# A change to a kernel

A Trainium2 kernel in raw Bass. Each change is traced through the code before it is run; then its result is given, and at the end why.

## The inputs

From the reference program:

~~~python
kernel_name = 'mk_seq_preln_d1_jaxref_r8_5cc6df'
_drawn_inputs = setup_inputs
def setup_inputs(seed: int=0):
    np.random.seed(seed)
    _w = jnp.asarray
    def _L0_attn_setup():
        import jax, jax.numpy as jnp
        import numpy as np
        HEADS = 16
        DIM_HEAD = 64
        ROT_DIM = 32
        SCALE = DIM_HEAD ** (-0.5)
        def _rope(x):
            n = x.shape[2]
            inv_freq = 1.0 / 10000.0 ** (jnp.arange(0, ROT_DIM, 2, dtype=jnp.float32) / ROT_DIM)
            ang = jnp.arange(n, dtype=jnp.float32)[:, None] * inv_freq[None, :]
            cos, sin = (jnp.cos(ang), jnp.sin(ang))
            x_rot, x_pass = (x[..., :ROT_DIM], x[..., ROT_DIM:])
            x1 = x_rot[..., 0::2]
            x2 = x_rot[..., 1::2]
            y1 = x1 * cos - x2 * sin
            y2 = x2 * cos + x1 * sin
            y = jnp.stack([y1, y2], axis=-1).reshape(x_rot.shape)
            return jnp.concatenate([y, x_pass], axis=-1)
        key = jax.random.key(seed)
        ks = jax.random.split(key, 5)
        b, n, d = (4, 256, 128)
        inner = HEADS * DIM_HEAD
        return {'queries': jax.random.normal(ks[0], (b, n, d), jnp.float32), 'Wq': jax.random.normal(ks[1], (d, inner), jnp.float32) * d ** (-0.5), 'Wkv': jax.random.normal(ks[2], (d, 2 * inner), jnp.float32) * d ** (-0.5), 'Wout': jax.random.normal(ks[3], (inner, d), jnp.float32) * inner ** (-0.5), 'bout': jnp.zeros((d,), jnp.float32)}
    _L0_attn_in = _L0_attn_setup()
    def _L0_ffn_setup():
        import jax, jax.numpy as jnp
        import numpy as np
        D_MODEL, D_FF, RANK = (128, 512, 32)
        B, S = (4, 512)
        key = jax.random.key(seed)
        ks = jax.random.split(key, 7)
        return {'x': jax.random.normal(ks[0], (B, S, D_MODEL), dtype=jnp.float32), 'U1': jax.random.normal(ks[1], (D_MODEL, RANK), dtype=jnp.float32) * 0.02, 'V1': jax.random.normal(ks[2], (RANK, D_FF), dtype=jnp.float32) * 0.02, 'b1': jnp.zeros((D_FF,), dtype=jnp.float32), 'U2': jax.random.normal(ks[3], (D_FF, RANK), dtype=jnp.float32) * 0.02, 'V2': jax.random.normal(ks[4], (RANK, D_MODEL), dtype=jnp.float32) * 0.02, 'b2': jnp.zeros((D_MODEL,), dtype=jnp.float32)}
    _L0_ffn_in = _L0_ffn_setup()
    _d = {'L0_attn_queries': _L0_attn_in['queries'], 'L0_attn_Wq': _L0_attn_in['Wq'], 'L0_attn_Wkv': _L0_attn_in['Wkv'], 'L0_attn_Wout': _L0_attn_in['Wout'], 'L0_attn_bout': _L0_attn_in['bout'], 'L0_ffn_U1': _L0_ffn_in['U1'], 'L0_ffn_V1': _L0_ffn_in['V1'], 'L0_ffn_b1': _L0_ffn_in['b1'], 'L0_ffn_U2': _L0_ffn_in['U2'], 'L0_ffn_V2': _L0_ffn_in['V2'], 'L0_ffn_b2': _L0_ffn_in['b2']}
    _x0 = _d['L0_attn_queries']
    _d['L0_attn_queries'] = jax.random.normal(jax.random.fold_in(jax.random.key(seed), 1), (4, 1024, 128), dtype=_x0.dtype)
    del _x0
    return _d
def setup_inputs(seed=0):
    import zlib
    import numpy as np
    out = dict(_drawn_inputs(seed))
    spreads = {'L0_attn_bout': (0.0, 0.1), 'L0_ffn_b1': (0.0, 0.8), 'L0_ffn_b2': (0.0, 0.336)}
    factors = {'L0_ffn_U1': 8.0, 'L0_ffn_V1': 8.0, 'L0_ffn_U2': 8.0, 'L0_ffn_V2': 8.0}
    for name, (base, spread) in spreads.items():
        noise = np.random.default_rng([zlib.crc32(name.encode()), seed]).standard_normal(out[name].shape)
        drawn = base * np.exp(spread * noise) if base else spread * noise
        out[name] = jnp.asarray(drawn.astype(out[name].dtype))
    for name, factor in factors.items():
        out[name] = (out[name] * factor).astype(out[name].dtype)
    return out
~~~

## The kernel

This version passes the check below. Parts that the changes do not touch are left out, as marked.

~~~python
from contextlib import ExitStack
import numpy as np
import concourse.bass as bass
from concourse import mybir
from concourse.alu_op_type import AluOpType as ALU
ACT = mybir.ActivationFunctionType
AX = mybir.AxisListType.X
F32, F16, BF16 = mybir.dt.float32, mybir.dt.float16, mybir.dt.bfloat16
B, N, D = 4, 1024, 128
HEADS, DH, ROT = 16, 64, 32
FF, RANK = 512, 32
P = 128
TILES = B * N // P
KT = N // P
GH = 4
GROUPS = B * HEADS // GH
GPB = HEADS // GH
QW = 256
SLOTS = GH * N // QW
VW = 2 * DH + 1
VP = VW + 1
WSCALE = 16.0
MSCALE = 4096.0
EXP_SCALE = DH ** -0.5 / (WSCALE * WSCALE)
EPS = 1e-5
UNITS = 16
HAND = 13 * 16
LEAD = 20
PROJ_AT = [(3, 3), (4, 0), (4, 1), (4, 3), (5, 0), (5, 1), (5, 3), (6, 0), (6, 1), (6, 3), (7, 0), (7, 3),
           (8, 0), (8, 1), (8, 3), (9, 0)]
PROJ = [(w, c, t) for w in "qk" for c in range(2) for t in ("rot", "swap", "pass")] + [("v", c, "v") for c in range(4)]
OUT_AT = {(4, 2): ("turn", 1, 0), (5, 2): ("turn", 1, 1), (6, 2): ("out", 1, 0), (7, 2): ("out", 1, 1),
          (12, 0): ("turn", 0, 0), (12, 2): ("turn", 0, 1), (13, 0): ("out", 0, 0), (13, 2): ("out", 0, 1)}
MAX_AT = [(3, 1), (7, 1), (11, 1), (15, 1)]
HAND_AT = {2: 3, 10: 0, 12: 1, 14: 2}
def tiles_of(first, last):
    out = []
    for k in range(SLOTS):
        for s in range(4):
            if (k, s) in PROJ_AT and not last:
                out.append((k, s, "proj", PROJ[PROJ_AT.index((k, s))]))
            if (k, s) in OUT_AT:
                kind, chunk, half = OUT_AT[k, s]
                if not (first and chunk == 1):
                    out.append((k, s, kind, (chunk, half)))
            if (k, s) in MAX_AT and not (last and k == SLOTS - 1):
                out += [(k, s, "max", (MAX_AT.index((k, s)), half)) for half in range(2)]
    return out
PRE_TILES = len(PROJ) + 2
FIRST_TILES = len(tiles_of(True, False))
MID_TILES = len(tiles_of(False, False))
assert PRE_TILES % 2 == 0 and FIRST_TILES % 2 == 0 and MID_TILES % 2 == 0
class Iteration:
    def __init__(self, i, first=False, last=False):
        self.i, self.first, self.last = i, first, last
        self.tiles = tiles_of(first, last)
        self.tile0 = PRE_TILES if first else PRE_TILES + FIRST_TILES + (i - 1) * MID_TILES
    def slot(self, k):
        return self.i * SLOTS + k
    def at(self, k, s):
        return [(n, t[2], t[3]) for n, t in enumerate(self.tiles) if t[:2] == (k, s)]
    def back(self, k, s, by):
        p = 4 * k + s - by
        return self.at(p // 4, p % 4) if p >= 0 else []
def build(nc, x_d, wq_d, wkv_d, wout_d, bout_d, u1_d, v1_d, b1_d, u2_d, v2_d, b2_d, rope_d, ident_d, out_d):
    with ExitStack() as ctx:
        def sb(name, shape, dt):
            return ctx.enter_context(nc.sbuf_tensor(name, shape, dt))
        def pb(name, shape, dt):
            return ctx.enter_context(nc.psum_tensor(name, shape, dt))
        def sem(name):
            return ctx.enter_context(nc.semaphore(name))
        X = sb("X", [P, TILES, D], F32)
        XT = sb("XT", [P, 2, B * N], F16)
        WQK = sb("WQK", [P, 2, 2, 3, HEADS * ROT], F16)
        WV = sb("WV", [P, 2, HEADS * DH], F16)
        WO = sb("WO", [P, HEADS * DH // P, D], F32)
        ROPE = sb("ROPE", [P, 2, N], F32)
        IDENT = sb("IDENT", [P, P], F32)
        IDENT16 = sb("IDENT16", [P, P], F16)
        BO = sb("BO", [P, D], F32)
# ... lines 82 to 86 left out
        U2 = sb("U2", [P, FF // P, RANK], F32)
        V2 = sb("V2", [RANK, D], F32)
        WRAW = sb("WRAW", [P, 3, HEADS * DH], F32)
        KHH = sb("KHH", [P, GH, N], F16)
        QHL = sb("QHL", [P, GH, N], F16)
        KL1 = sb("KL1", [P, GH, N], F16)
        QHM = sb("QHM", [P, GH, N], F16)
        V = sb("V", [P, GH, KT * VP], F16)
        KS = sb("KS", [P, 2, 2, N], F16)
        QS = sb("QS", [P, 2, 2, N], F16)
        VS = sb("VS", [P, GH, KT * VP], F16)
        T1 = sb("T1", [P, 512], F32)
        T2 = sb("T2", [P, 512], F32)
        YR = sb("YR", [P, 512], F32)
        PF = sb("PF", [P, 4, 1024], F32)
        PR = sb("PR", [P, 4, 1024], F16)
        OS = sb("OS", [P, 2, 2, VW], F32)
        ON = sb("ON", [P, 2, DH], F32)
        RS = sb("RS", [P, 2], F32)
        OG = sb("OG", [P, 2, KT, P], F32)
        OT = sb("OT", [P, N], F32)
        MX = sb("MX", [P, 2, UNITS], F32)
        MJ = sb("MJ", [P, KT], F32)
        MN = sb("MN", [P, KT], F16)
        ST = sb("ST", [P, TILES, 6], F32)
        MV = sb("MV", [P, TILES, 2], F32)
        VE = sb("VE", [P, TILES], F32)
        MINUS_HALF = sb("MINUS_HALF", [P, TILES], F32)
        RSTD = sb("RSTD", [P, TILES], F32)
        XN = PF[:, :, :].rearrange("p a (t d) -> p (a t) d", d=D)
        XT2 = KHH[:, :, :].bitcast(F32).rearrange("p a b -> p (a b)")
        PT2 = QHL[:, :, :].bitcast(F32).rearrange("p a b -> p (a b)")
        HG = KS[:, :, :, :].bitcast(F32).rearrange("p a b c -> p (a b c)")
        HG2 = QS[:, :, :, :].bitcast(F32).rearrange("p a b c -> p (a b c)")
        QT2 = KL1[:, :, :].bitcast(F32).rearrange("p a b -> p (a b)")
        S = [pb(f"S{n}", [P, 2, QW], F32) for n in range(2)]
        M = [pb(f"M{n}", [P, 512], F32) for n in range(2)]
        O = [pb(f"O{n}", [P, 2, 256], F32) for n in range(2)]
        T = [pb(f"TILE{n}", [P, 512], F32) for n in range(2)]
# ... lines 126 to 129 left out
        w_hi, w_lo, w_swap, set_up, bias_in = sem("w_hi"), sem("w_lo"), sem("w_swap"), sem("set_up"), sem("bias_in")
        tile_made = sem("tile_made")
        rot_read, rot_sum, rot_hi, rot_lo = sem("rot_read"), sem("rot_sum"), sem("rot_hi"), sem("rot_lo")
        pass_hi, pass_lo, v_hi, v_lo = sem("pass_hi"), sem("pass_lo"), sem("v_hi"), sem("v_lo")
        turned, added, max_row = sem("turned"), sem("added"), sem("max_row")
        handed = [sem(f"handed{h}") for h in range(GH)]
        unit_made, unit_max, joined, max_scaled = sem("unit_made"), sem("unit_max"), sem("joined"), sem("max_scaled")
        scored, exped, rest_made = sem("scored"), sem("exped"), sem("rest_made")
        pv_done, o_copied, o_sum, o_recip, normed = sem("pv_done"), sem("o_copied"), sem("o_sum"), sem("o_recip"), sem("normed")
        f_stats, f_aggr, f_xn = sem("f_stats"), sem("f_aggr"), sem("f_xn")
        f_turn, f_xt, f_p, f_pc, f_h, f_g, f_q, f_qc, f_y, f_out = (
            sem(f"f_{n}") for n in ("turn", "xt", "p", "pc", "h", "g", "q", "qc", "y", "out"))
        f_bias, stored = sem("f_bias"), sem("stored")
        half_set = sem("half_set")
        b1_turned, b1_copied = sem("b1_turned"), sem("b1_copied")
        def wait(e, s, value):
            if not (isinstance(value, int) and value <= 0):
                e.wait_ge(s, value)
        def freed(kind, args, it):
            if kind == "proj":
                w, c, t = args
                g = it.i + 1
                if t in ("rot", "swap"):
                    return rot_read, g * 8 + ("qk".index(w) * 2 + c) * 2 + (t == "swap") + 1
                if t == "pass":
                    return pass_lo, g * 4 + "qk".index(w) * 2 + c + 1
                return v_lo, g * 4 + c + 1
            if kind == "max":
                return max_row, (it.i * GH + 1 + args[0]) * 2 + args[1] + 1
            chunk, half = args
            nth = (it.i * 2 - chunk) * 2 + half + 1
            return (turned if kind == "turn" else added), nth
# ... lines 162 to 167 left out
        def proj_tile(e, args, g, bank):
            w, c, t = args
            gi, b = g % GPB, g // GPB
            if w == "v":
                for r in range(2):
                    rows = bass.ds(b * N + (2 * c + r) * P, P)
                    cols = bass.ds(gi * GH * DH, GH * DH)
                    for n, (xp, wp) in enumerate(((0, 0), (0, 1), (1, 0))):
                        mm = e.matmul(T[bank][:, r * 256:(r + 1) * 256], XT[:, xp, rows], WV[:, wp, cols],
                                      start=(n == 0), stop=(n == 2))
            else:
                rows, cols = bass.ds(b * N + c * 512, 512), bass.ds(gi * GH * ROT, GH * ROT)
                kind = ("rot", "swap", "pass").index(t)
                for n, (xp, wp) in enumerate(((0, 0), (0, 1), (1, 0))):
                    mm = e.matmul(T[bank][:, :], WQK[:, "qk".index(w), wp, kind, cols], XT[:, xp, rows],
                                  start=(n == 0), stop=(n == 2))
            mm.then_inc(tile_made, 1)
        def max_tile(e, head, half, bank):
            if half == 0:
                e.wait_ge(max_scaled, head + 1)
            for j in range(4):
                mm = e.matmul(T[bank][DH:DH + 1, j * P:(j + 1) * P], MN[:, half * 4 + j:half * 4 + j + 1],
                              IDENT16[:, :], start=True, stop=True)
            mm.then_inc(tile_made, 1)
        def turn_tile(e, chunk, half, bank):
            for j in range(4):
                mm = e.transpose(T[bank][:, j * P:(j + 1) * P], OG[:, chunk, half * 4 + j, :], IDENT[:, :])
            mm.then_inc(tile_made, 1)
        def out_tile(e, chunk, half, bank, pair):
            for j in range(4):
                q = half * 4 + j
                mm = e.matmul(T[bank][:, j * P:(j + 1) * P], OT[:, q * P:(q + 1) * P], WO[:, pair, :],
                              start=True, stop=True)
            mm.then_inc(tile_made, 1)
        def pe_tiles(e, it, k, s):
            for n, kind, args in it.at(k, s):
                (kind0, args0), it0 = before(it, n)
                e.wait_ge(*freed(kind0, args0, it0))
                bank = n % 2
                if kind == "proj":
                    proj_tile(e, args, it.i + 1, bank)
                elif kind == "max":
                    max_tile(e, it.i * GH + 1 + args[0], args[1], bank)
                elif kind == "turn":
                    chunk, half = args
                    e.wait_ge(normed, it.slot(8 if chunk == 0 else 0))
                    turn_tile(e, chunk, half, bank)
                else:
                    chunk, half = args
                    e.wait_ge(*freed("turn", (chunk, 1), it))
                    out_tile(e, chunk, half, bank, ((it.i - chunk) % GPB) * 2 + chunk)
        def pe_scores(e, it, k, s):
            n, h, quarter = it.slot(k), k // 4, k % 4
            if quarter == 0 and s == 0:
                e.wait_ge(max_row, (it.i * GH + h) * 2 + 2)
            wait(e, exped, 4 * n + s - 1)
            for kk in range(2):
                keys = slice((2 * s + kk) * P, (2 * s + kk + 1) * P)
                rows = slice(quarter * QW, (quarter + 1) * QW)
                e.matmul(S[s % 2][:, kk, :], KHH[:, h, keys], QHL[:, h, rows], start=True, stop=False)
                mm = e.matmul(S[s % 2][:, kk, :], KL1[0:DH + 1, h, keys], QHM[0:DH + 1, h, rows],
                              start=False, stop=True)
            mm.then_inc(scored, 1)
        def pe_values(e, n, k, s):
            qt, half, h, bank = s % 2, s // 2, (k % SLOTS) // 4, k % 2
            if s == 0:
                wait(e, o_copied, n - 1)
            if qt == 0:
                e.wait_ge(rest_made, 2 * n + half + 1)
            buf = (2 * k + half) % 4
            hi = PF[:, buf, :].bitcast(BF16)
            for j in range(4):
                kt = half * 4 + j
                at = j * QW + qt * P
                vals = V[:, h, kt * VP:kt * VP + VW]
                e.matmul(O[bank][:, qt, 0:VW], hi[:, 2 * at + 1:2 * (at + P):2], vals,
                         start=(s == 0 and j == 0), stop=False, skip_group_check=True)
                mm = e.matmul(O[bank][:, qt, 0:VW], PR[:, buf, at:at + P], vals,
                              start=False, stop=(half == 1 and j == 3), skip_group_check=True)
            if s == 3:
                mm.then_inc(pv_done, 1)
        def pe_slot(e, it, k):
            for s in range(4):
                if not it.first or k > 0:
                    pe_values(e, it.slot(k - 1), k - 1, s)
                pe_tiles(e, it, k, s)
                pe_scores(e, it, k, s)
                if not (it.last and 4 * k + LEAD + s >= GH * UNITS):
                    place_u = 4 * k + LEAD + s
                    fills = it.i + place_u // (GH * UNITS) + 1
                    u = it.slot(k) * 4 + LEAD + s
                    place, unit = (place_u // UNITS) % GH, place_u % UNITS
                    if unit == 0:
                        e.wait_ge(handed[place], HAND * fills)
                    e.wait_ge(unit_max, u - 1)
                    e.matmul(M[s % 2][:, :], QHL[:, place, (unit // 2) * P:(unit // 2 + 1) * P],
                             KHH[:, place, (unit % 2) * 512:(unit % 2 + 1) * 512],
                             start=True, stop=True).then_inc(unit_made, 1)
        def act_tile(e, kind, args, made, g, bank):
            if kind == "proj" and args[2] == "pass":
                w, c, _ = args
                st = (QS, KS)["qk".index(w)]
                e.wait_ge(tile_made, made)
                if w == "q" and c == 0:
                    wait(e, handed[GH - 1], HAND * g)
                e.activation(st[:, 0, 1, c * 512:(c + 1) * 512], T[bank][:, :], ACT.Copy).then_inc(pass_hi, 1)
            elif kind == "proj" and args[2] == "v":
                c = args[1]
                e.wait_ge(tile_made, made)
                for r in range(2):
                    dst = VS[:, :, :].rearrange("p h (t v) -> p h t v", v=VP)[:, :, 2 * c + r, 0:DH]
                    src = T[bank][:, r * 256:(r + 1) * 256].rearrange("p (h d) -> p h d", d=DH)
                    cp = e.activation(dst, src, ACT.Copy)
                cp.then_inc(v_hi, 1)
        def act_rot(e, args, g):
            w, c, _ = args
            st, nth = (QS, KS)["qk".index(w)], "qk".index(w) * 2 + c
            e.wait_ge(rot_sum, g * 4 + nth + 1)
            if nth == 0:
                wait(e, handed[GH - 1], HAND * g)
            e.activation(st[:, 0, 0, c * 512:(c + 1) * 512], YR[:, :], ACT.Copy).then_inc(rot_hi, 1)
        def act_max(e, head, place, half, made, bank):
            e.wait_ge(tile_made, made)
            e.activation(QHM[DH:DH + 1, place, half * 512:(half + 1) * 512], T[bank][DH:DH + 1, :],
                         ACT.Copy).then_inc(max_row, 1)
        def act_tiles(e, it, k, s):
            for n, kind, args in it.at(k, s):
                made, bank = it.tile0 + n + 1, n % 2
                if kind == "proj":
                    act_tile(e, kind, args, made, it.i + 1, bank)
                elif kind == "max":
                    if args[1] == 0:
                        wait(e, scored, (it.i * GH + 1 + args[0]) * 16 - 48)
                    act_max(e, None, (1 + args[0]) % GH, args[1], made, bank)
                elif kind == "turn":
                    e.wait_ge(tile_made, made)
                    e.activation(OT[:, args[1] * 512:(args[1] + 1) * 512], T[bank][:, :], ACT.Copy).then_inc(turned, 1)
            for n, kind, args in it.back(k, s, 2):
                if kind == "proj" and args[2] == "swap":
                    act_rot(e, args, it.i + 1)
        def act_copy_out(e, n, k):
            e.wait_ge(pv_done, n + 1)
            wait(e, normed, n - 1)
            e.activation(OS[:, k % 2, :, :], O[k % 2][:, :, 0:VW], ACT.Copy).then_inc(o_copied, 1)
        def act_slot(e, it, k):
            n = it.slot(k)
            for s in range(4):
                e.wait_ge(scored, 4 * n + s + 1)
                if s % 2 == 0:
                    wait(e, pv_done, n - 1)
                e.activation(PF[:, (2 * k + s // 2) % 4, (s % 2) * 512:(s % 2 + 1) * 512],
                             S[s % 2][:, :, :].rearrange("p a b -> p (a b)"), ACT.Exp,
                             scale=EXP_SCALE).then_inc(exped, 1)
                if s == 0 and (not it.first or k >= 2):
                    act_copy_out(e, it.slot(k - 2), k)
                act_tiles(e, it, k, s)
        def dve_tile(e, kind, args, made, g, bank):
            w, c, t = args
            nth = "qkv".index(w) * 2 + c
            cols = slice(c * 512, (c + 1) * 512)
            if t in ("rot", "swap"):
                e.wait_ge(tile_made, made)
                if t == "rot":
                    wait(e, rot_sum, g * 4 + nth)
                e.tensor_tensor((T1, T2)[t == "swap"][:, :], T[bank][:, :], ROPE[:, int(t == "swap"), cols],
                                ALU.mult).then_inc(rot_read, 1)
                if t == "swap":
                    e.wait_ge(rot_read, (g * 4 + nth) * 2 + 2)
# ... lines 336 to 348 left out
        def dve_rot(e, args, g):
            w, c, _ = args
            st, nth = (QS, KS)["qk".index(w)], "qk".index(w) * 2 + c
            cols = slice(c * 512, (c + 1) * 512)
            e.wait_ge(rot_hi, g * 4 + nth + 1)
            e.tensor_tensor(st[:, 1, 0, cols], YR[:, :], st[:, 0, 0, cols], ALU.subtract).then_inc(rot_lo, 1)
        def dve_tiles(e, it, k, s):
            for n, kind, args in it.back(k, s, 1):
                made, bank = it.tile0 + n + 1, n % 2
                if kind == "proj":
                    dve_tile(e, kind, args, made, it.i + 1, bank)
                elif kind == "out":
                    chunk, half = args
                    b = (it.i - chunk) // GPB
                    e.wait_ge(tile_made, made)
                    xs = X[:, bass.ds(b * KT + half * 4, 4), :]
                    e.tensor_tensor(xs, T[bank][:, :].rearrange("p (t d) -> p t d", d=D), xs, ALU.add).then_inc(added, 1)
            for n, kind, args in it.back(k, s, 3):
                if kind == "proj" and args[2] == "swap":
                    dve_rot(e, args, it.i + 1)
        def dve_unit(e, u, head, place_u):
            unit, side = place_u % UNITS, (place_u // UNITS) % 2
            e.wait_ge(unit_made, u + 1)
            e.tensor_reduce(MX[:, side, unit:unit + 1], M[unit % 2][:, :], AX, ALU.max).then_inc(unit_max, 1)
            if unit == UNITS - 1:
                e.wait_ge(unit_max, u + 1)
                e.tensor_reduce(MJ[:, :], MX[:, side, :].rearrange("p (q c) -> p q c", c=2), AX, ALU.max).then_inc(joined, 1)
                e.wait_ge(joined, head + 1)
                wait(e, max_row, 2 * head)
                e.tensor_scalar(MN[:, :], MJ[:, :], -1.0 / MSCALE, None, ALU.mult).then_inc(max_scaled, 1)
        def dve_rest(e, n, k, pair):
            buf = (2 * k + pair) % 4
            e.wait_ge(exped, 4 * n + 2 * pair + 2)
            e.tensor_tensor(PR[:, buf, :], PF[:, buf, :], PF[:, buf, :].bitcast(BF16)[:, 1:2048:2],
                            ALU.subtract).then_inc(rest_made, 1)
        def dve_norm(e, n, k):
            h, side = (k % SLOTS) // 4, k % 2
            e.wait_ge(o_copied, n + 1)
            wait(e, normed, n)
            e.tensor_tensor(ON[:, :, :], OS[:, side, :, 0:DH], OS[:, side, :, DH:2 * DH], ALU.add).then_inc(o_sum, 1)
            e.reciprocal(RS[:, :].rearrange("p (a b) -> p a b", b=1), OS[:, side, :, 2 * DH:VW]).then_inc(o_recip, 1)
            e.wait_ge(o_sum, n + 1)
            e.wait_ge(o_recip, n + 1)
            q = (k % 4) * 2
            for r in range(2):
                ts = e.tensor_scalar(OG[:, h // 2, q + r, (h % 2) * DH:(h % 2 + 1) * DH], ON[:, r, :],
                                     RS[:, r:r + 1], None, ALU.mult)
            ts.then_inc(normed, 1)
        def dve_slot(e, it, k):
            n = it.slot(k)
            for s in range(4):
                dve_tiles(e, it, k, s)
                place_u = 4 * k + s + LEAD - 1
                if not (it.last and place_u >= GH * UNITS):
                    dve_unit(e, 4 * n + s + LEAD - 1, it.i * GH + place_u // UNITS, place_u)
                if s == 0 and (not it.first or k > 0):
                    dve_rest(e, it.slot(k - 1), k - 1, 1)
                if s == 2:
                    dve_rest(e, n, k, 0)
                if s == 1 and (not it.first or k >= 2):
                    if (k - 2) % SLOTS == 0:
                        if not it.first:
                            e.wait_ge(*freed("turn", (0, 1), Iteration(it.i - 1)))
                    if k - 2 == 8 and not it.first:
                        e.wait_ge(*freed("turn", (1, 1), it))
                    dve_norm(e, it.slot(k - 2), k - 2)
        def hand_over(sp, h):
            rows = slice(32 * h, 32 * h + 32)
            for dst, st, top, hl in ((KHH, KS, 0, 0), (KHH, KS, DH, 0), (KL1, KS, 0, 1), (QHL, QS, 0, 0),
                                     (QHL, QS, DH, 1), (QHM, QS, 0, 0)):
                for t in range(2):
                    sp.dma_start(dst[top + 32 * t:top + 32 * t + 32, h, :], st[rows, hl, t, :]).then_inc(handed[h], 16)
            sp.dma_start(V[:, h, :], VS[:, h, :]).then_inc(handed[h], 16)
        def sp_iteration(sp, it):
            for k, h in HAND_AT.items():
                if (it.first if h == GH - 1 else it.last):
                    continue
                if h == 0:
                    sp.wait_ge(rot_lo, (it.i + 1) * 4 + 4)
                    sp.wait_ge(pass_lo, (it.i + 1) * 4 + 4)
                    sp.wait_ge(v_lo, (it.i + 1) * 4 + 4)
                sp.wait_ge(pv_done, (it.i - (h == GH - 1)) * 16 + 4 * h + 4)
                hand_over(sp, h)
        block = ctx.enter_context(nc.Block())
        def loop(e, body):
            body(e, Iteration(0, first=True))
            with e.Fori(1, GROUPS - 1) as i:
                body(e, Iteration(i))
            body(e, Iteration(GROUPS - 1, last=True))
        END = GROUPS * SLOTS
        end = Iteration(GROUPS)
        FC = B * N // 512
# ... lines 441 to 443 left out
        def _(sp):
            xr = x_d.rearrange("b (t p) d -> p (b t) d", p=P)
            sp.dma_start(X[:, 0:KT, :], xr[:, 0:KT, :]).then_inc(x_in[0], 16)
            sp.dma_start(IDENT[:, :], ident_d).then_inc(rope_in, 16)
            sp.dma_start(WRAW[:, 1:3, :], wkv_d.rearrange("p (a n) -> p a n", a=2)).then_inc(w_in, 16)
            sp.dma_start(ROPE[:, :, :], rope_d.rearrange("p (a n) -> p a n", a=2)).then_inc(rope_in, 16)
            for b in range(1, B):
                sp.dma_start(X[:, b * KT:(b + 1) * KT, :], xr[:, b * KT:(b + 1) * KT, :]).then_inc(x_in[b], 16)
            sp.dma_start(WO[:, :, :], wout_d.rearrange("(c p) n -> p c n", p=P)).then_inc(wo_in, 16)
            sp.wait_ge(rot_lo, 4)
            sp.wait_ge(pass_lo, 4)
            sp.wait_ge(v_lo, 4)
            sp.wait_ge(set_up, 3)
            for h in range(GH):
                hand_over(sp, h)
            loop(sp, sp_iteration)
            for c in range(FC):
                sp.wait_ge(f_out, c + 1)
                sp.dma_start(out_d.rearrange("b (t p) d -> p (b t) d", p=P)[:, 4 * c:4 * c + 4, :],
                             X[:, 4 * c:4 * c + 4, :]).then_inc(stored, 16)
            sp.wait_ge(stored, 16 * FC)
        @block.gpsimd
        def _(pool):
            def take_rstd(nth, t0, t1):
                pool.wait_ge(var_eps, nth + 1)
                pool.tensor_tensor(RSTD[:, t0:t1], VE[:, t0:t1], MINUS_HALF[:, t0:t1], ALU.pow).then_inc(rstd, 1)
            pool.memset(MINUS_HALF[:, :], -0.5).then_inc(half_set, 1)
            pool.wait_ge(half_set, 1)
            take_rstd(0, 0, KT)
            pool.wait_ge(rstd, 1)
            pool.memset(KL1[DH:DH + 32, :, :], MSCALE).then_inc(set_up, 1)
            pool.wait_ge(set_up, 1)
            pool.memset(VS[:, :, :].rearrange("p h (t v) -> p h t v", v=VP)[:, :, :, 2 * DH:VP], WSCALE).then_inc(set_up, 1)
            pool.wait_ge(rope_in, 32)
            pool.tensor_copy(IDENT16[:, :], IDENT[:, :]).then_inc(set_up, 1)
            for w in range(2):
                pool.wait_ge(w_lo, 2 * w + 1)
                pair = WQK[:, w, :, 0, :].rearrange("p a (n e) -> p a n e", e=2)
                swap = WQK[:, w, :, 1, :].rearrange("p a (n e) -> p a n e", e=2)
                pool.tensor_scalar(swap[:, :, :, 0], pair[:, :, :, 1], -1.0, None, ALU.mult).then_inc(w_swap, 1)
                pool.tensor_copy(swap[:, :, :, 1], pair[:, :, :, 0]).then_inc(w_swap, 1)
            for b in range(1, B):
                take_rstd(b, b * KT, (b + 1) * KT)
# ... lines 487 to 495 left out
        def _(act):
# ... lines 497 to 512 left out
            def xt_part(c):
                act.wait_ge(xt_made, c + 1)
                act.activation(XT[:, 0, c * 512:(c + 1) * 512], S[c % 2][:, :, :].rearrange("p a b -> p (a b)"),
                               ACT.Copy).then_inc(xt_hi, 1)
# ... lines 517 to 525 left out
            for c in range(2, 8):
                xt_part(c)
            act.wait_ge(b1_turned, 1)
            act.activation(B1[:, :], M[0][:, 0:FF // P], ACT.Copy).then_inc(b1_copied, 1)
            act.wait_ge(handed[0], HAND)
            for half in range(2):
                act_max(act, 0, 0, half, len(PROJ) + half + 1, half)
            def body(e, it):
                for k in range(SLOTS):
                    act_slot(e, it, k)
# ... lines 536 to 538 left out
            for half in range(2):
                act.wait_ge(tile_made, tail0 + half + 1)
                act.activation(OT[:, half * 512:(half + 1) * 512], T[half][:, :], ACT.Copy).then_inc(turned, 1)
            for c in range(FC):
                act.wait_ge(f_turn, c + 1)
                act.activation(XT2[:, (c % 4) * 512:(c % 4 + 1) * 512], M[0][:, :], ACT.Copy).then_inc(f_xt, 1)
                for f in range(4):
# ... lines 546 to 552 left out
        def _(pe):
# ... lines 554 to 568 left out
            for n, args in enumerate(PROJ):
                if n >= 2:
                    pe.wait_ge(*freed("proj", PROJ[n - 2], pre))
                proj_tile(pe, args, 0, n % 2)
            for c in range(2, 8):
# ... lines 574 to 576 left out
            pe.wait_ge(b1_copied, 1)
            pe.wait_ge(set_up, 3)
            for u in range(LEAD):
                if u % UNITS == 0:
                    pe.wait_ge(handed[u // UNITS], HAND)
                wait(pe, unit_max, u - 1)
                unit = u % UNITS
                pe.matmul(M[u % 2][:, :], QHL[:, u // UNITS, (unit // 2) * P:(unit // 2 + 1) * P],
                          KHH[:, u // UNITS, (unit % 2) * 512:(unit % 2 + 1) * 512],
                          start=True, stop=True).then_inc(unit_made, 1)
                if u == UNITS + 1:
                    for half in range(2):
                        pe.wait_ge(*freed("proj", PROJ[len(PROJ) - 2 + half], pre))
                        max_tile(pe, 0, half, half)
            pe.wait_ge(xt_lo, 8)
            def body(e, it):
                for k in range(SLOTS):
                    if k == 4 and it.first:
                        e.wait_ge(wo_in, 16)
                    pe_slot(e, it, k)
            loop(pe, body)
            for s in range(4):
                pe_values(pe, END - 1, SLOTS - 1, s)
            pe.wait_ge(normed, END)
            lastit = Iteration(GROUPS - 1, last=True)
            for half in range(2):
                kind, args = lastit.tiles[half - 2][2:]
                pe.wait_ge(*freed(kind, args, lastit))
                turn_tile(pe, 1, half, half)
            pe.wait_ge(turned, GROUPS * 4)
            for half in range(2):
                out_tile(pe, 1, half, half, HEADS // 2 - 1)
            pe.wait_ge(unit_max, 64 * UNITS)
            pe.wait_ge(exped, 4 * END)
            def part_a(c):
                pe.wait_ge(f_xn, c + 1)
                wait(pe, f_xt, c)
                for j in range(4):
                    mm = pe.transpose(M[0][:, j * P:(j + 1) * P], XN[:, (4 * c + j) % 32, :], IDENT[:, :])
                mm.then_inc(f_turn, 1)
                pe.wait_ge(f_xt, c + 1)
                wait(pe, f_pc, c)
                pe.matmul(M[1][0:RANK, :], U1[:, :], XT2[:, (c % 4) * 512:(c % 4 + 1) * 512],
                          start=True, stop=True).then_inc(f_p, 1)
# ... lines 621 to 648 left out
        def _(dve):
# ... lines 650 to 664 left out
            def batch_stats(b):
                dve.wait_ge(x_in[b], 16)
                ln_stats(b * KT, (b + 1) * KT, stats, aggr, b)
            def batch_apply(b):
                dve.wait_ge(rstd, b + 1)
                ln_apply(b * KT, (b + 1) * KT, xn_made)
            def xt_part(c):
                dve.wait_ge(xt_hi, c + 1)
                cols = slice(c * 512, (c + 1) * 512)
                dve.tensor_tensor(XT[:, 1, cols], S[c % 2][:, :, :].rearrange("p a b -> p (a b)"), XT[:, 0, cols],
                                  ALU.subtract).then_inc(xt_lo, 1)
# ... lines 676 to 697 left out
                batch_apply(b)
                xt_part(2 * b)
                xt_part(2 * b + 1)
            for u in range(LEAD - 1):
                dve_unit(dve, u, u // UNITS, u)
            def body(e, it):
                for k in range(SLOTS):
                    if it.first and k == 12:
                        e.wait_ge(bias_in, B)
                    dve_slot(e, it, k)
# ... lines 708 to 726 left out
            def copy_p(c):
                dve.wait_ge(f_p, c + 1)
                dve.tensor_copy(PT2[0:RANK, (c % 4) * 512:(c % 4 + 1) * 512], M[1][0:RANK, :]).then_inc(f_pc, 1)
# ... lines 730 to 739 left out
def rope_table():
    inv = np.float32(1.0) / np.float32(10000.0) ** (np.arange(0, ROT, 2, dtype=np.float32) / np.float32(ROT))
    ang = np.arange(N, dtype=np.float32)[:, None] * inv[None, :]
    both = [np.tile(np.repeat(f(ang).T, 2, axis=0), (GH, 1)) for f in (np.cos, np.sin)]
    return np.ascontiguousarray(np.concatenate(both, axis=1).astype(np.float32))
ROPE_TABLE = rope_table()
IDENTITY = np.eye(P, dtype=np.float32)
_INS = ["L0_attn_queries", "L0_attn_Wq", "L0_attn_Wkv", "L0_attn_Wout", "L0_attn_bout", "L0_ffn_U1", "L0_ffn_V1",
        "L0_ffn_b1", "L0_ffn_U2", "L0_ffn_V2", "L0_ffn_b2"]
def kernel(**inputs):
# ... lines 750 to 754 left out
    args = [nc.dram_tensor(n, a.shape, mybir.dt.from_np(a.dtype), kind="ExternalInput").ap() for n, a in arrays.items()]
    args.append(nc.dram_tensor("out", (B, N, D), F32, kind="ExternalOutput").ap())
# ... lines 757 to 760 left out
~~~

## The check

Each version is built for the chip and then run in the instruction-level simulator with its race detector on. The run must end, and the outputs must be finite and agree with the reference within bounds. A version can fail by a data race, a semaphore race, a deadlock, NaN or inf, wrong values, a read of memory that it has not written, or a refusal by the build. The simulator fills memory that was never written with NaN and refuses most reads of bytes that still belong to an earlier tile.

## Change 1, to the kernel above

~~~diff
--- before.py
+++ after.py
@@ -24,15 +24,17 @@
 EXP_SCALE = DH ** -0.5 / (WSCALE * WSCALE)
 EPS = 1e-5
 UNITS = 16
-HAND = 13 * 16
-LEAD = 20
+HALF = 8
+FOLDS = 4
+HAND = 6 * 16
+LEAD = 22
 PROJ_AT = [(3, 3), (4, 0), (4, 1), (4, 3), (5, 0), (5, 1), (5, 3), (6, 0), (6, 1), (6, 3), (7, 0), (7, 3),
            (8, 0), (8, 1), (8, 3), (9, 0)]
 PROJ = [(w, c, t) for w in "qk" for c in range(2) for t in ("rot", "swap", "pass")] + [("v", c, "v") for c in range(4)]
-OUT_AT = {(4, 2): ("turn", 1, 0), (5, 2): ("turn", 1, 1), (6, 2): ("out", 1, 0), (7, 2): ("out", 1, 1),
+OUT_AT = {(4, 2): ("turn", 1, 0), (5, 2): ("turn", 1, 1), (6, 2): ("out", 1, 0), (8, 2): ("out", 1, 1),
           (12, 0): ("turn", 0, 0), (12, 2): ("turn", 0, 1), (13, 0): ("out", 0, 0), (13, 2): ("out", 0, 1)}
-MAX_AT = [(3, 1), (7, 1), (11, 1), (15, 1)]
-HAND_AT = {2: 3, 10: 0, 12: 1, 14: 2}
+MAX_AT = [(3, 2), (7, 2), (11, 2), (15, 2)]
+HAND_ORDER = [("qk", 3), ("v", 3), ("qk", 0), ("qk", 1), ("v", 0), ("v", 1), ("qk", 2), ("v", 2)]
 def tiles_of(first, last):
     out = []
     for k in range(SLOTS):
@@ -87,13 +89,14 @@
         U2 = sb("U2", [P, FF // P, RANK], F32)
         V2 = sb("V2", [RANK, D], F32)
         WRAW = sb("WRAW", [P, 3, HEADS * DH], F32)
-        KHH = sb("KHH", [P, GH, N], F16)
-        QHL = sb("QHL", [P, GH, N], F16)
-        KL1 = sb("KL1", [P, GH, N], F16)
-        QHM = sb("QHM", [P, GH, N], F16)
+        QK = sb("QK", [P, GH, 4, N], F16)
+        KHH = QK[:, :, 0, :]
+        KL1 = QK[:, :, 1, :]
+        QHL = QK[:, :, 2, :]
+        QHM = QK[:, :, 3, :]
         V = sb("V", [P, GH, KT * VP], F16)
-        KS = sb("KS", [P, 2, 2, N], F16)
-        QS = sb("QS", [P, 2, 2, N], F16)
+        STAGE = sb("STAGE", [P, 4, 2, N], F16)
+        KS, QS = STAGE[:, 0:2, :, :], STAGE[:, 2:4, :, :]
         VS = sb("VS", [P, GH, KT * VP], F16)
         T1 = sb("T1", [P, 512], F32)
         T2 = sb("T2", [P, 512], F32)
@@ -105,20 +108,16 @@
         RS = sb("RS", [P, 2], F32)
         OG = sb("OG", [P, 2, KT, P], F32)
         OT = sb("OT", [P, N], F32)
-        MX = sb("MX", [P, 2, UNITS], F32)
-        MJ = sb("MJ", [P, KT], F32)
-        MN = sb("MN", [P, KT], F16)
+        MS = sb("MS", [P, 2, HALF // 2, N], F16)
+        MN = sb("MN", [P, 2, KT], F16)
         ST = sb("ST", [P, TILES, 6], F32)
         MV = sb("MV", [P, TILES, 2], F32)
         VE = sb("VE", [P, TILES], F32)
         MINUS_HALF = sb("MINUS_HALF", [P, TILES], F32)
         RSTD = sb("RSTD", [P, TILES], F32)
         XN = PF[:, :, :].rearrange("p a (t d) -> p (a t) d", d=D)
-        XT2 = KHH[:, :, :].bitcast(F32).rearrange("p a b -> p (a b)")
-        PT2 = QHL[:, :, :].bitcast(F32).rearrange("p a b -> p (a b)")
-        HG = KS[:, :, :, :].bitcast(F32).rearrange("p a b c -> p (a b c)")
-        HG2 = QS[:, :, :, :].bitcast(F32).rearrange("p a b c -> p (a b c)")
-        QT2 = KL1[:, :, :].bitcast(F32).rearrange("p a b -> p (a b)")
+        XT2, PT2, QT2, _ = (QK[:, h, :, :].rearrange("p a b -> p (a b)").bitcast(F32) for h in range(GH))
+        HG, HG2 = (STAGE[:, a:a + 2, :, :].rearrange("p a b c -> p (a b c)").bitcast(F32) for a in (0, 2))
         S = [pb(f"S{n}", [P, 2, QW], F32) for n in range(2)]
         M = [pb(f"M{n}", [P, 512], F32) for n in range(2)]
         O = [pb(f"O{n}", [P, 2, 256], F32) for n in range(2)]
@@ -133,7 +132,8 @@
         pass_hi, pass_lo, v_hi, v_lo = sem("pass_hi"), sem("pass_lo"), sem("v_hi"), sem("v_lo")
         turned, added, max_row = sem("turned"), sem("added"), sem("max_row")
         handed = [sem(f"handed{h}") for h in range(GH)]
-        unit_made, unit_max, joined, max_scaled = sem("unit_made"), sem("unit_max"), sem("joined"), sem("max_scaled")
+        v_handed = [sem(f"v_handed{h}") for h in range(GH)]
+        unit_made, unit_copied, folded, max_found = (sem(n) for n in ("unit_made", "unit_copied", "folded", "max_found"))
         scored, exped, rest_made = sem("scored"), sem("exped"), sem("rest_made")
         pv_done, o_copied, o_sum, o_recip, normed = sem("pv_done"), sem("o_copied"), sem("o_sum"), sem("o_recip"), sem("normed")
         f_stats, f_aggr, f_xn = sem("f_stats"), sem("f_aggr"), sem("f_xn")
@@ -182,11 +182,11 @@
                     mm = e.matmul(T[bank][:, :], WQK[:, "qk".index(w), wp, kind, cols], XT[:, xp, rows],
                                   start=(n == 0), stop=(n == 2))
             mm.then_inc(tile_made, 1)
-        def max_tile(e, head, half, bank):
+        def max_tile(e, head, side, half, bank):
             if half == 0:
-                e.wait_ge(max_scaled, head + 1)
+                e.wait_ge(max_found, 2 * head + 2)
             for j in range(4):
-                mm = e.matmul(T[bank][DH:DH + 1, j * P:(j + 1) * P], MN[:, half * 4 + j:half * 4 + j + 1],
+                mm = e.matmul(T[bank][DH:DH + 1, j * P:(j + 1) * P], MN[:, side, half * 4 + j:half * 4 + j + 1],
                               IDENT16[:, :], start=True, stop=True)
             mm.then_inc(tile_made, 1)
         def turn_tile(e, chunk, half, bank):
@@ -207,7 +207,7 @@
                 if kind == "proj":
                     proj_tile(e, args, it.i + 1, bank)
                 elif kind == "max":
-                    max_tile(e, it.i * GH + 1 + args[0], args[1], bank)
+                    max_tile(e, it.i * GH + 1 + args[0], (1 + args[0]) % 2, args[1], bank)
                 elif kind == "turn":
                     chunk, half = args
                     e.wait_ge(normed, it.slot(8 if chunk == 0 else 0))
@@ -228,10 +228,12 @@
                 mm = e.matmul(S[s % 2][:, kk, :], KL1[0:DH + 1, h, keys], QHM[0:DH + 1, h, rows],
                               start=False, stop=True)
             mm.then_inc(scored, 1)
-        def pe_values(e, n, k, s):
+        def pe_values(e, n, k, s, fills):
             qt, half, h, bank = s % 2, s // 2, (k % SLOTS) // 4, k % 2
             if s == 0:
                 wait(e, o_copied, n - 1)
+                if k % 4 == 0:
+                    e.wait_ge(v_handed[h], 16 * (fills + 1))
             if qt == 0:
                 e.wait_ge(rest_made, 2 * n + half + 1)
             buf = (2 * k + half) % 4
@@ -249,7 +251,7 @@
         def pe_slot(e, it, k):
             for s in range(4):
                 if not it.first or k > 0:
-                    pe_values(e, it.slot(k - 1), k - 1, s)
+                    pe_values(e, it.slot(k - 1), k - 1, s, it.i)
                 pe_tiles(e, it, k, s)
                 pe_scores(e, it, k, s)
                 if not (it.last and 4 * k + LEAD + s >= GH * UNITS):
@@ -259,7 +261,7 @@
                     place, unit = (place_u // UNITS) % GH, place_u % UNITS
                     if unit == 0:
                         e.wait_ge(handed[place], HAND * fills)
-                    e.wait_ge(unit_max, u - 1)
+                    e.wait_ge(unit_copied, u - 1)
                     e.matmul(M[s % 2][:, :], QHL[:, place, (unit // 2) * P:(unit // 2 + 1) * P],
                              KHH[:, place, (unit % 2) * 512:(unit % 2 + 1) * 512],
                              start=True, stop=True).then_inc(unit_made, 1)
@@ -309,6 +311,13 @@
             e.wait_ge(pv_done, n + 1)
             wait(e, normed, n - 1)
             e.activation(OS[:, k % 2, :, :], O[k % 2][:, :, 0:VW], ACT.Copy).then_inc(o_copied, 1)
+        def act_unit(e, u, half, place_u):
+            e.wait_ge(unit_made, u + 1)
+            if place_u % HALF == 0:
+                wait(e, max_found, half - 1)
+            q, c = (place_u % HALF) // 2, place_u % 2
+            e.activation(MS[:, (place_u // HALF) % 2, q, c * 512:(c + 1) * 512], M[place_u % 2][:, :], ACT.Copy,
+                         scale=-1.0 / MSCALE).then_inc(unit_copied, 1)
         def act_slot(e, it, k):
             n = it.slot(k)
             for s in range(4):
@@ -321,6 +330,9 @@
                 if s == 0 and (not it.first or k >= 2):
                     act_copy_out(e, it.slot(k - 2), k)
                 act_tiles(e, it, k, s)
+                place_u = 4 * k + s + LEAD - 1
+                if not (it.last and place_u >= GH * UNITS):
+                    act_unit(e, 4 * n + s + LEAD - 1, it.i * (GH * UNITS // HALF) + place_u // HALF, place_u)
         def dve_tile(e, kind, args, made, g, bank):
             w, c, t = args
             nth = "qkv".index(w) * 2 + c
@@ -366,16 +378,19 @@
             for n, kind, args in it.back(k, s, 3):
                 if kind == "proj" and args[2] == "swap":
                     dve_rot(e, args, it.i + 1)
-        def dve_unit(e, u, head, place_u):
-            unit, side = place_u % UNITS, (place_u // UNITS) % 2
-            e.wait_ge(unit_made, u + 1)
-            e.tensor_reduce(MX[:, side, unit:unit + 1], M[unit % 2][:, :], AX, ALU.max).then_inc(unit_max, 1)
-            if unit == UNITS - 1:
-                e.wait_ge(unit_max, u + 1)
-                e.tensor_reduce(MJ[:, :], MX[:, side, :].rearrange("p (q c) -> p q c", c=2), AX, ALU.max).then_inc(joined, 1)
-                e.wait_ge(joined, head + 1)
-                wait(e, max_row, 2 * head)
-                e.tensor_scalar(MN[:, :], MJ[:, :], -1.0 / MSCALE, None, ALU.mult).then_inc(max_scaled, 1)
+        def dve_fold(e, half, place, part):
+            ms = MS[:, place % 2, :, :]
+            if part == 0:
+                e.wait_ge(unit_copied, (half + 1) * HALF)
+            for level in ((0,), (1, 2), (3,))[part]:
+                w = N // 2 >> level
+                if level:
+                    e.wait_ge(folded, half * FOLDS + level)
+                e.tensor_tensor(ms[:, :, 0:w], ms[:, :, 0:w], ms[:, :, w:2 * w], ALU.min).then_inc(folded, 1)
+            if part == 2:
+                e.wait_ge(folded, (half + 1) * FOLDS)
+                e.tensor_reduce(MN[:, (place // 2) % 2, (place % 2) * 4:(place % 2) * 4 + 4], ms[:, :, 0:w], AX,
+                                ALU.min).then_inc(max_found, 1)
         def dve_rest(e, n, k, pair):
             buf = (2 * k + pair) % 4
             e.wait_ge(exped, 4 * n + 2 * pair + 2)
@@ -398,9 +413,11 @@
             n = it.slot(k)
             for s in range(4):
                 dve_tiles(e, it, k, s)
-                place_u = 4 * k + s + LEAD - 1
-                if not (it.last and place_u >= GH * UNITS):
-                    dve_unit(e, 4 * n + s + LEAD - 1, it.i * GH + place_u // UNITS, place_u)
+                for part in range(3):
+                    place_u = 4 * k + s + LEAD - 2 - part
+                    if place_u % HALF == HALF - 1 and not (it.last and place_u >= GH * UNITS):
+                        place = place_u // HALF
+                        dve_fold(e, it.i * (GH * UNITS // HALF) + place, place, part)
                 if s == 0 and (not it.first or k > 0):
                     dve_rest(e, it.slot(k - 1), k - 1, 1)
                 if s == 2:
@@ -412,23 +429,30 @@
                     if k - 2 == 8 and not it.first:
                         e.wait_ge(*freed("turn", (1, 1), it))
                     dve_norm(e, it.slot(k - 2), k - 2)
-        def hand_over(sp, h):
+        def hand_over(sp, what, h):
             rows = slice(32 * h, 32 * h + 32)
-            for dst, st, top, hl in ((KHH, KS, 0, 0), (KHH, KS, DH, 0), (KL1, KS, 0, 1), (QHL, QS, 0, 0),
-                                     (QHL, QS, DH, 1), (QHM, QS, 0, 0)):
-                for t in range(2):
-                    sp.dma_start(dst[top + 32 * t:top + 32 * t + 32, h, :], st[rows, hl, t, :]).then_inc(handed[h], 16)
-            sp.dma_start(V[:, h, :], VS[:, h, :]).then_inc(handed[h], 16)
+            if what == "v":
+                sp.dma_start(V[:, h, :], VS[:, h, :]).then_inc(v_handed[h], 16)
+                return
+            for t in range(2):
+                top, low = slice(32 * t, 32 * t + 32), slice(DH + 32 * t, DH + 32 * t + 32)
+                sp.dma_start(QK[top, h, 0:2, :], STAGE[rows, 0:2, t, :]).then_inc(handed[h], 16)
+                sp.dma_start(QK[top, h, 2:4, :], STAGE[rows, 2:3, t, :].broadcast_to([32, 2, N])).then_inc(handed[h], 16)
+                sp.dma_start(QK[low, h, 0:3:2, :], STAGE[rows, 0:4:3, t, :]).then_inc(handed[h], 16)
         def sp_iteration(sp, it):
-            for k, h in HAND_AT.items():
+            for what, h in HAND_ORDER:
                 if (it.first if h == GH - 1 else it.last):
                     continue
-                if h == 0:
+                if what == "v":
+                    if h == 0:
+                        sp.wait_ge(v_lo, (it.i + 1) * 4 + 4)
+                    sp.wait_ge(pv_done, (it.i - (h == GH - 1)) * 16 + 4 * h + 4)
+                elif h == 0:
                     sp.wait_ge(rot_lo, (it.i + 1) * 4 + 4)
                     sp.wait_ge(pass_lo, (it.i + 1) * 4 + 4)
-                    sp.wait_ge(v_lo, (it.i + 1) * 4 + 4)
-                sp.wait_ge(pv_done, (it.i - (h == GH - 1)) * 16 + 4 * h + 4)
-                hand_over(sp, h)
+                else:
+                    sp.wait_ge(scored, (it.i - (h == GH - 1)) * 64 + 16 * h + 16)
+                hand_over(sp, what, h)
         block = ctx.enter_context(nc.Block())
         def loop(e, body):
             body(e, Iteration(0, first=True))
@@ -452,10 +476,12 @@
             sp.dma_start(WO[:, :, :], wout_d.rearrange("(c p) n -> p c n", p=P)).then_inc(wo_in, 16)
             sp.wait_ge(rot_lo, 4)
             sp.wait_ge(pass_lo, 4)
-            sp.wait_ge(v_lo, 4)
             sp.wait_ge(set_up, 3)
             for h in range(GH):
-                hand_over(sp, h)
+                hand_over(sp, "qk", h)
+            sp.wait_ge(v_lo, 4)
+            for h in range(GH):
+                hand_over(sp, "v", h)
             loop(sp, sp_iteration)
             for c in range(FC):
                 sp.wait_ge(f_out, c + 1)
@@ -471,7 +497,7 @@
             pool.wait_ge(half_set, 1)
             take_rstd(0, 0, KT)
             pool.wait_ge(rstd, 1)
-            pool.memset(KL1[DH:DH + 32, :, :], MSCALE).then_inc(set_up, 1)
+            pool.memset(QK[DH:DH + 32, :, 1, :], MSCALE).then_inc(set_up, 1)
             pool.wait_ge(set_up, 1)
             pool.memset(VS[:, :, :].rearrange("p h (t v) -> p h t v", v=VP)[:, :, :, 2 * DH:VP], WSCALE).then_inc(set_up, 1)
             pool.wait_ge(rope_in, 32)
@@ -527,9 +553,11 @@
                 xt_part(c)
             act.wait_ge(b1_turned, 1)
             act.activation(B1[:, :], M[0][:, 0:FF // P], ACT.Copy).then_inc(b1_copied, 1)
-            act.wait_ge(handed[0], HAND)
-            for half in range(2):
-                act_max(act, 0, 0, half, len(PROJ) + half + 1, half)
+            for u in range(LEAD - 1):
+                act_unit(act, u, u // HALF, u)
+                if u == UNITS + 2:
+                    for half in range(2):
+                        act_max(act, 0, 0, half, len(PROJ) + half + 1, half)
             def body(e, it):
                 for k in range(SLOTS):
                     act_slot(e, it, k)
@@ -579,15 +607,15 @@
             for u in range(LEAD):
                 if u % UNITS == 0:
                     pe.wait_ge(handed[u // UNITS], HAND)
-                wait(pe, unit_max, u - 1)
+                wait(pe, unit_copied, u - 1)
                 unit = u % UNITS
                 pe.matmul(M[u % 2][:, :], QHL[:, u // UNITS, (unit // 2) * P:(unit // 2 + 1) * P],
                           KHH[:, u // UNITS, (unit % 2) * 512:(unit % 2 + 1) * 512],
                           start=True, stop=True).then_inc(unit_made, 1)
-                if u == UNITS + 1:
+                if u == UNITS + 2:
                     for half in range(2):
                         pe.wait_ge(*freed("proj", PROJ[len(PROJ) - 2 + half], pre))
-                        max_tile(pe, 0, half, half)
+                        max_tile(pe, 0, 0, half, half)
             pe.wait_ge(xt_lo, 8)
             def body(e, it):
                 for k in range(SLOTS):
@@ -596,7 +624,7 @@
                     pe_slot(e, it, k)
             loop(pe, body)
             for s in range(4):
-                pe_values(pe, END - 1, SLOTS - 1, s)
+                pe_values(pe, END - 1, SLOTS - 1, s, GROUPS - 1)
             pe.wait_ge(normed, END)
             lastit = Iteration(GROUPS - 1, last=True)
             for half in range(2):
@@ -606,7 +634,7 @@
             pe.wait_ge(turned, GROUPS * 4)
             for half in range(2):
                 out_tile(pe, 1, half, half, HEADS // 2 - 1)
-            pe.wait_ge(unit_max, 64 * UNITS)
+            pe.wait_ge(unit_copied, 64 * UNITS)
             pe.wait_ge(exped, 4 * END)
             def part_a(c):
                 pe.wait_ge(f_xn, c + 1)
@@ -698,8 +726,9 @@
                 batch_apply(b)
                 xt_part(2 * b)
                 xt_part(2 * b + 1)
-            for u in range(LEAD - 1):
-                dve_unit(dve, u, u // UNITS, u)
+            for half in range(2):
+                for part in range(3):
+                    dve_fold(dve, half, half, part)
             def body(e, it):
                 for k in range(SLOTS):
                     if it.first and k == 12:
~~~

### Trace

1. The diff, hunk by hunk.
 - Constants: `HAND = 6 * 16`, `LEAD = 22`, `OUT_AT`, `MAX_AT`, `HAND_ORDER`.
 - Buffers: KHH, KL1, QHL, QHM become planes 0 to 3 of `QK`; KS and QS become planes of `STAGE`.
 - `MS` and a two-sided `MN` replace `MX`, `MJ`. The tail aliases XT2, PT2, QT2, HG, HG2 are redrawn.
 - Semaphores: `v_handed[h]`, `unit_copied`, `folded`, `max_found` are new; `unit_max`, `joined`, `max_scaled` go.
 - PE: `max_tile` takes a side, `pe_values` waits on `v_handed`, and units wait on `unit_copied`.
 - ACT: `act_unit` copies M banks to `MS`. DVE: `dve_fold` replaces `dve_unit`.
 - SP: `hand_over` splits into "qk" and "v", and `sp_iteration` gets new gates.
 - Prologue and tail calls follow suit.

2. Do the new hand-over DMAs carry the same bytes? STAGE planes are 0 K-hi, 1 K-lo, 2 Q-hi, 3 Q-lo. `QK[top, h, 0:2, :]` takes planes 0 and 1, giving KHH and KL1. `QK[top, h, 2:4, :]` takes plane 2 twice, giving QHL and QHM. `QK[low, h, 0:3:2, :]` takes `0:4:3`, so K-hi goes to KHH and Q-lo to QHL. This matches the old six pairs. Three DMAs for each of two `t` make 6 × 16 = 96 = `HAND`. Row 64 of KL1 (memset) and of QHM (max row) is not written by any of them. The bytes are right.

3. Do the aliases fit? `QK[:, h, :, :]` is 4096 fp16 = 2048 fp32, and XT2 uses at most 4 × 512. Two STAGE planes are also 2048 fp32. They fit.

4. Space: MS adds 2·4·1024·2 = 16384 bytes. The printed buffers in bytes per partition are X 16384, XT 16384, WQK 12288, WV 4096, WO 4096, ROPE 8192, IDENT 512, IDENT16 256, BO 512, U2 512, V2 512, WRAW 12288, QK 32768, V 8320, STAGE 16384, VS 8320, T1/T2/YR 6144, PF 16384, PR 8192, OS 2064, ON 512, RS 8, OG 8192, OT 4096, MS 16384, MN 32 and ST to RSTD 768+256+384. That is 205240. The Trainium skill's SBUF page gives about 208 KiB usable, leaving about 7,600. The declarations on lines 82 to 86 are left out; U1, V1 and the FFN biases at natural shapes need under 4 KiB. No overflow is shown.

5. Is the maximum computed properly? ACT writes fp16 of −M/4096, 8 units per half, at row block `q` and columns `c*512`. Rounding is monotonic, so the minimum of rounded values equals the old rounded maximum, negated. Folds have w = 512, 256, 128, 64, and the reduce takes 64 columns. `folded` rises by 4 per half, matching `FOLDS`, and each level waits for the one before. Reduction to `MN[:, (place // 2) % 2, ...]` fills columns 0 to 3 and 4 to 7. The values agree.

6. Does the LEAD schedule deadlock? With p = 4k + s, PE makes unit p+22, ACT copies p+21, and DVE folds with p+20, p+19, p+18. Head 1 ends at unit 31: PE p=9, ACT p=10, DVE parts at p=11, 12, 13. Its max tile is at (3,2), p=14, and its scores begin at p=16. PE's `unit_copied >= u - 1` needs the ACT copy at p−1, which needs only PE work up to p−1. In the prologue, unit 18 needs 17 copies, and the max tile after it needs `max_found` 2, from units 0 to 15; ACT copies unit 18 and then runs `act_max`, the order PE makes them. The last total is 16 × 64 = 1024 = 64·UNITS. No cycle appears.

7. Are MS and MN reused safely? ACT waits `max_found >= half - 1` before the first unit of a half, so the half two back was reduced. MN of one side is rewritten two heads later; ACT's `act_max` for the old head precedes the later copies that DVE awaits through `unit_copied`. That chain replaces the removed `wait(e, max_row, 2 * head)`.

8. Is QK overwritten too early? For h = 1, 2, 3 the gate is `scored`, at 64i + 16h + 16 (previous iteration for h = 3), exactly the last score of that head. For h = 0 there is no scored wait, but `pass_lo` for group i+1 needs the PE tile at (7,3), after head 0's scores at slots 0 to 3. The Trainium skill's TensorE page says matmuls complete in program order. The unit reads of the place precede its scores on PE. This closes.

9. Is STAGE safe against the next projection? ACT waits `handed[GH - 1]` at `HAND * g`. The other places' `handed` waits were passed by PE before the proj tile: place 2 of group i at (2,2), before (3,3). ACT inherits that through `tile_made`. STAGE is covered.

10. Is VS covered too? Formerly V's DMA incremented `handed[h]`, so the ACT wait on `HAND * g` of `handed[3]` also meant that VS had been read by place 3. Now `sp.dma_start(V[:, h, :], VS[:, h, :]).then_inc(v_handed[h], 16)` raises another semaphore. Its only printed waiter is `e.wait_ge(v_handed[h], 16 * (fills + 1))` in `pe_values`, taken when the value slot is 0, 4, 8 or 12. With values one slot late, those waits stand at PE slots 1, 5, 9 and 13, at s = 0.

11. The ACT writer of VS is `act_tile` for "v": it waits only `tile_made`, then writes `VS` for all four heads. The v tiles are `PROJ` indices 12 to 15, at (8,0), (8,1), (8,3), (9,0). At (8,0) of iteration 0, writing group 1, PE has passed `v_handed[0]` and `v_handed[1]`, not `v_handed[2]` (slot 9) nor `v_handed[3]` (slot 13). So the SP reads of VS[:, 2, :] and VS[:, 3, :] for group 0 have no completion wait before the ACT write.

12. Could another chain order them? SP issues the v DMAs after the qk ones, so no `handed` count of group 0 follows them. The next SP DMAs, `("qk", 0)` for group 1, are awaited by PE only at (10,2). ACT's `handed[3]` wait covers qk DMAs alone. The Trainium skill's DMA page says that one queue does not order DMAs and that the completion semaphore is the available order. Iteration i ≥ 1 repeats this: ("v", 3) of group i is issued after `pv_done` 16i and awaited at slot 13, while the VS write comes at slot 8. Unprinted parts of `dve_tile` are unchanged and cannot name the new `v_handed`; the ACT writer is printed in full. The write-after-read has no order.

13. Remaining: moving ("out", 1, 1) to (8,2) leaves the tile counts even, and DVE adds it at (8,3) before (9,0) reuses its bank. V itself is guarded by `pv_done`. These hold.

14. Weighing: values, space and progress look sound. The VS reuse lost its completion wait when V left `handed`. In time the DMA would usually be long finished, so the values would be right, but no semaphore proves it. The forecast is a data race between the V hand-over's read of VS (heads 2, 3) and ACT's next-group write, first in iteration 0 slot 8.

Verdict before the run: it fails with a data race (chance of passing: 10 in 100).

### Result

The version failed with a data race.

~~~text
RaceCondition: Single-core race (core 0)
WRITE(VS) without proper synchronization with prior op READ(VS) that updates v_handed2 to 16, but this WRITE only waited on v_handed2 >= 0. The prior op is SDMA packets on HWDGE queue of SP (qSPDynamicHW) engines 0,1,2,3,4,5,6,7,8,9,10,11,12,13,14,15 (#34 on engine 0).
Prior Instruction I-90 :  SP DMACopy out=[dt.float16@V_set+2080:[[4160, 128], [1, 1040]]] in=[dt.float16@VS_set+2080:[[4160, 128], [1, 1040]]] queue=qSPDynamicHW mode=Copy oob_is_err=True cce_op=AluOpType.bypass single_packet=False ant_dge_precooked=False  update:S[v_handed2]+=16
Current Instruction I-587 : ACT Activation wait:S[tile_made]>=35 out=[dt.float16@VS_set:[[4160, 128], [1040, 4], [1, 64]]] in=[dt.float32@TILE0_set:[[512, 128], [1, 256]], 0, 1, 0] func=ActivationFunctionType.Copy 
~~~

## Trying a fix

Steps 10 to 12 found it. I-90 is the `v_handed2` read of `VS[:, 2, :]`; I-587 is `act_tile`'s first v copy, whose `tile_made>=35` is 18 + 17, the tile at (8,0). The writer needs all four `v_handed` counts at `16 * g`.

~~~diff
--- before.py
+++ after.py
@@ -277,4 +277,7 @@
                 c = args[1]
                 e.wait_ge(tile_made, made)
+                if c == 0:
+                    for read in v_handed:
+                        wait(e, read, 16 * g)
                 for r in range(2):
                     dst = VS[:, :, :].rearrange("p h (t v) -> p h t v", v=VP)[:, :, 2 * c + r, 0:DH]
~~~

Before group g is written, each place has had g V hand-overs, so `16 * g` counts every read; the later v tiles follow on ACT. Group 0 skips the wait. No deadlock should follow: ("v", 3) of group i needs only `scored` 64i and `pv_done` 16i, before slot 8. Further increments follow the new write through `v_lo`. The remaining risk is a second race, in the new MS, QK or tail aliases, that this one hid. Chance of passing: 82 in 100.

The patched version passed the check.

The pass confirms that ACT can take the four counts at (8,0) without deadlock; the patched version was not run on a chip. This cures the fault. The waits on places 0 and 1 add no order: PE passed those counts at slots 1 and 5, and `tile_made` carries them to ACT. ("v", 3) does not need "only" two counts: SP also waits earlier for `rot_lo`, `pass_lo` and `v_lo`. That `v_lo` follows the write rests on left-out lines.

## Why change 1 failed

The deciding rule is on the DMA page that step 12 names: the full completion increment shows that a transfer is done, and here no wait ahead of the `VS` write covers it.

Before the change, V's DMA raised `handed[h]` (13 × 16). ACT's wait on `handed[GH - 1]` covered place 3; PE's waits, inherited through `tile_made`, covered the others.

A chip has no order here either. An overwrite during the read would hand mixed groups to V.

The trace in hindsight. The forecast of a data race was right, and steps 10 to 12 decided it: the completion wait was lost when V left `handed`, and PE takes the new counts at slots 1, 5, 9 and 13, on both sides of the v tile at (8,0).

The message names head 2 alone. By the code heads 0 and 1 are already ordered, and in iteration 0 head 3 is as open as head 2.

The patched version's pass supports steps 2 to 7 on values, space and progress. Step 4 rested partly on left-out declarations. Step 12's statement that one queue does not order DMAs is too wide: within one ring a later packet's write comes after an earlier packet's read. That gives no order here, since no printed wait before the first racing `VS` write counts a later DMA of that queue. Step 14's remark that the DMA would usually be long finished was not tested.

To carry over. When a DMA is moved to its own semaphore, look for every writer that relied on the old semaphore to know that the DMA had read its source, including waits inherited through another engine, and check that the new semaphore is awaited, or that another wait orders the read, before each source buffer is refilled.
